# A change to a kernel

A Trainium2 kernel in raw Bass. Each change is traced through the code before it is run; then its result is given, and at the end why.

## The inputs

From the reference program:

~~~python
kernel_name = 'mk_macaron_d1_jaxref_r8_966a44'
_drawn_inputs = setup_inputs
def setup_inputs(seed: int=0):
    np.random.seed(seed)
    _w = jnp.asarray
    def _L0_attn_setup():
        import jax, jax.numpy as jnp
        import numpy as np
        HIDDEN = 256
        KEY_DIM = 256
        NUM_HEADS = 16
        EPS = 1e-05
        def rms_norm(x, w, eps=EPS):
            ms = jnp.mean(x * x, axis=-1, keepdims=True)
            return x * jax.lax.rsqrt(ms + eps) * w
        key = jax.random.key(seed)
        ks = jax.random.split(key, 6)
        bound = 1.0 / np.sqrt(HIDDEN)
        x = jax.random.normal(ks[0], (2, 256, HIDDEN), dtype=jnp.float32)
        rms_w = jnp.ones((HIDDEN,), dtype=jnp.float32)
        Wq = jax.random.uniform(ks[1], (HIDDEN, KEY_DIM), jnp.float32, -bound, bound)
        Wk = jax.random.uniform(ks[2], (HIDDEN, KEY_DIM), jnp.float32, -bound, bound)
        Wv = jax.random.uniform(ks[3], (HIDDEN, KEY_DIM), jnp.float32, -bound, bound)
        Wo = jax.random.uniform(ks[4], (KEY_DIM, HIDDEN), jnp.float32, -bound, bound)
        return {'x': x, 'rms_w': rms_w, 'Wq': Wq, 'Wk': Wk, 'Wv': Wv, 'Wo': Wo}
    _L0_attn_in = _L0_attn_setup()
    def _L0_ffn_setup():
        import jax, jax.numpy as jnp
        import numpy as np
        B, S, D, FF, E = (4, 256, 256, 1024, 2)
        key = jax.random.key(seed)
        k0, k1, k2, k3, k4 = jax.random.split(key, 5)
        s = 0.02
        return {'hidden_states': jax.random.normal(k0, (B, S, D), jnp.float32), 'gate_w': jax.random.normal(k1, (E, D), jnp.float32) * s, 'w_gate': jax.random.normal(k2, (E, FF, D), jnp.float32) * s, 'w_up': jax.random.normal(k3, (E, FF, D), jnp.float32) * s, 'w_down': jax.random.normal(k4, (E, D, FF), jnp.float32) * s}
    _L0_ffn_in = _L0_ffn_setup()
    _d = {'L0_attn_x': _L0_attn_in['x'], 'L0_attn_rms_w': _L0_attn_in['rms_w'], 'L0_attn_Wq': _L0_attn_in['Wq'], 'L0_attn_Wk': _L0_attn_in['Wk'], 'L0_attn_Wv': _L0_attn_in['Wv'], 'L0_attn_Wo': _L0_attn_in['Wo'], 'L0_ffn_gate_w': _L0_ffn_in['gate_w'], 'L0_ffn_w_gate': _L0_ffn_in['w_gate'], 'L0_ffn_w_up': _L0_ffn_in['w_up'], 'L0_ffn_w_down': _L0_ffn_in['w_down']}
    _x0 = _d['L0_attn_x']
    _d['L0_attn_x'] = jax.random.normal(jax.random.fold_in(jax.random.key(seed), 1), (8, 512, 256), dtype=_x0.dtype)
    del _x0
    return _d
def setup_inputs(seed=0):
    import zlib
    import numpy as np
    out = dict(_drawn_inputs(seed))
    spreads = {'L0_attn_rms_w': (1.0, 0.6)}
    factors = {'L0_attn_Wq': 8.0,
     'L0_attn_Wk': 8.0,
     'L0_attn_Wv': 2.836,
     'L0_attn_Wo': 2.777,
     'L0_ffn_gate_w': 5.196,
     'L0_ffn_w_gate': 3.817,
     'L0_ffn_w_up': 3.774,
     'L0_ffn_w_down': 3.773}
    for name, (base, spread) in spreads.items():
        noise = np.random.default_rng([zlib.crc32(name.encode()), seed]).standard_normal(out[name].shape)
        drawn = base * np.exp(spread * noise) if base else spread * noise
        out[name] = jnp.asarray(drawn.astype(out[name].dtype))
    for name, factor in factors.items():
        out[name] = (out[name] * factor).astype(out[name].dtype)
    return out
~~~

## The kernel

This version passes the check below. Parts that the changes do not touch are left out, as marked.

~~~python
from contextlib import ExitStack
import concourse.bass as bass
from concourse import mybir
F32 = mybir.dt.float32
F32R = mybir.dt.float32r
BF16 = mybir.dt.bfloat16
F16 = mybir.dt.float16
I32 = mybir.dt.int32
ALU = mybir.AluOpType
ACT = mybir.ActivationFunctionType
AX = mybir.AxisListType
P = 128
B, S, D = 8, 512, 256
E, FF = 2, 1024
H = 16
HD = D // H
T = S // P
# ... lines 18 to 35 stand in the diff
DE = 2 * FB * D
XSCALE = 2.0**11
H_SCALE = 2.0**-54
PASSES = [[("first", 0)], [("first", 1)], [("first", 2), ("first", 3)], [("first", 4), ("first", 5)], [("second", 0)],
# ... lines 40 to 45 left out
for batches, slots in zip(PASSES, SLOTS):
    ITEM_AT.append(ITEM_AT[-1] + len(batches))
    SLOT_AT.append(SLOT_AT[-1] + slots)
UNITS = [(n, s, q) for n, slots in enumerate(SLOTS) for s in range(slots) for q in range(2)]
# ... lines 50 to 58 stand in the diff
FIRST_LATE = min(u for u in SPARE if UNITS[u][0] >= 2)
S_FILLS = [[(0, 3, 0)], [(1, 3, 0)], [(0, 2, 0), (0, 0, 384)], [(1, 2, 0), (1, 0, 384)], [(0, 1, 0), (1, 1, 256)]]
ST_FILLS = [[(0, 0, 0)], [(1, 0, 0)], [(0, 1, 0), (0, 3, 384)], [(1, 1, 0), (1, 3, 384)], [(0, 2, 0), (1, 2, 256)]]
KINDS = len(S_FILLS)
FILLS = KINDS * PAIRS
PARTS = B * GROUPS
PROJ = [("q", 0), ("k", 0), ("v", 0), ("v", 1), ("q", 1), ("k", 1)]
NP = len(PROJ)
GU_PIECES, DOWN_PIECES = 8, 4
PIECES = GU_PIECES + DOWN_PIECES + KB
UNIT_POINTS = 6
SLOT_POINTS = 2 * UNIT_POINTS
PASS_AT = [SLOT_POINTS * at for at in SLOT_AT[:4]] + [336, 396, 462, 522, 630, 738, 798, 865]
PART_AT = 115
PART_POINTS = 21
FILL_POINTS = PART_POINTS / 10
LEAD = 33
PAIR_LAG = 9
# ... lines 77 to 83 stand in the diff
SOFTMAX_AT = 31
PV_LAG = 3
OUT_AT = [122, 123.5, 125.5, 127.5]
# ... lines 87 to 89 left out
START_AT = {("l_stats", 0): -60, ("l_stats", 1): -59.9, ("l_rstd", 0): -59.8, ("l_norm", 0): -59.7,
# ... lines 91 to 97 stand in the diff
def master():
    plan = []
    def put(at, *stage):
        plan.append((at, len(plan), stage))
# ... lines 102 to 105 left out
        for kb in range(KB):
# ... lines 107 to 113 left out
    for k, (n, i, what, b) in enumerate(ITEMS):
# ... lines 115 to 117 left out
        at = PASS_AT[n] - LEAD - PAIR_LAG * (len(PASSES[n]) - 1 - i)
# ... lines 119 to 122 left out
        for stage, part, off in ROUTE_STEPS:
# ... lines 124 to 128 left out
    for w, at in enumerate(MAX_AT):
        put(at, "w_max", w)
    for k, at in enumerate(SCALE_AT):
# ... lines 132 to 135 left out
    for b in range(B):
        first = GROUPS * b
        norm = [("stats", b, 0), ("stats", b, 1), ("rstd", b), ("norm", b), ("transpose", b, "attn", 0),
                ("transpose", b, "attn", 1)]
        for where, stage in zip(NORM_AT, norm):
            put(part_at(first, where), *stage)
# ... lines 142 to 148 stand in the diff
    for p in range(PARTS):
        put(part_at(p, QK_IN_AT[p % GROUPS]), "qk_in", p)
        for f in range(FILLS):
            put(part_at(p, f * FILL_POINTS), "scores", p, f)
            at = part_at(p, SOFTMAX_AT + (f + 0.5) * FILL_POINTS)
# ... lines 154 to 164 left out
        self.eng, self.sem, self.n = eng, sem, 0
# ... lines 166 to 169 left out
def macaron(nc, x, rms_w, gate_w, w_gate, w_up, w_down, w_attn, out):
    with ExitStack() as ctx:
        def sb(name, shape, dt):
            return ctx.enter_context(nc.sbuf_tensor(name, shape, dt))
        def bank(name):
            return ctx.enter_context(nc.psum_tensor(name, [P, S], F32))
        def sem(name):
            return ctx.enter_context(nc.semaphore(name))
# ... lines 178 to 183 left out
        x_buf = [sb(f"x_buf{n}", [P, T, D], F32) for n in range(XBUFS)]
        o_buf = sb("o_buf", [P, T, D], F32)
# ... lines 186 to 190 left out
        xt_hi = sb("xt_hi", [P, KB, S], F32R)
        xt_lo = sb("xt_lo", [P, KB, S], F32R)
# ... lines 193 to 207 stand in the diff
        ones = sb("ones", [P, P], BF16)
        ident16 = sb("ident16", [P, P], BF16)
# ... lines 210 to 212 left out
        rms_col = sb("rms_col", [P, KB], F32)
# ... lines 214 to 219 left out
        minus_mean = sb("minus_mean", [P, T], F32)
# ... lines 221 to 229 stand in the diff
        l_mean_var = sb("l_mean_var", [P, T, 2], F32)
# ... lines 231 to 242 left out
        place = [sb(f"place{n}", [P, T], I32) for n in range(ROUTES)]
# ... lines 244 to 263 stand in the diff
        small_in, x_in, x_out = sem("small_in"), sems("x_in", B), sems("x_out", B)
        max_saved, max_in = sem("max_saved"), sem("max_in")
        qk_saved, qk_loaded = sems("qk_saved", HALVES), sems("qk_loaded", GROUPS)
        zeroed, scattered, xt_loaded = sems("zeroed", 2), sem("scattered"), sem("xt_loaded")
        y_saved, gathered = sems("y_saved", 2), sem("gathered")
        const_ready, ones_ready, diff_ready = sem("const_ready"), sem("ones_ready"), sem("diff_ready")
        zero_ready, v_ones_ready = sem("zero_ready"), sem("v_ones_ready")
        w_sum_done, w_max_done, w_top_done, w_two_done, w_scale_done = (
            sem("w_sum_done"), sem("w_max_done"), sem("w_top_done"), sem("w_two_done"), sem("w_scale_done"))
        w_two_out = sem("w_two_out")
        w_hi_done, w_ready = sem("w_hi_done"), sem("w_ready")
        l_stats, l_rstd, l_xn, l_hi, l_lo = sem("l_stats"), sem("l_rstd"), sem("l_xn"), sem("l_hi"), sem("l_lo")
        l_dlogit, l_exp, l_prefix, l_pos = sem("l_dlogit"), sem("l_exp"), sem("l_prefix"), sem("l_pos")
        stats_done, rstd_done, res_scale_done = sem("stats_done"), sem("rstd_done"), sem("res_scale_done")
        xn_ready = sem("xn_ready")
        t_done, xt_hi_done, xt_lo_done = sem("t_done"), sem("xt_hi_done"), sem("xt_lo_done")
        g_done, u_done, tanh_done = sem("g_done"), sem("u_done"), sem("tanh_done")
# ... lines 281 to 291 stand in the diff
        def flat(ap):
            return ap.rearrange("p a b -> p (a b)")
# ... lines 294 to 297 left out
        raw, stage, split = [], [], []
        for e in range(E):
            for kind, w in ((0, w_gate), (1, w_up)):
# ... lines 301 to 307 stand in the diff
            for q in range(2):
# ... lines 309 to 313 left out
        for kb in range(KB):
# ... lines 315 to 321 left out
        sets = {st[1:3]: n for n, st in enumerate([st for st in order if st[0] == "transpose" and st[3] == 0])}
        free, last = {}, None
        for st in order:
# ... lines 325 to 331 stand in the diff
                        "w_scale": lambda k: (w_scale_done, k + 1)}[st[0]](*st[1:])
# ... lines 333 to 340 left out
        def up_bank(u):
            return ps_st if u in SPARE else ps_u
# ... lines 343 to 348 stand in the diff
        @block.sync
        def _(sp):
            def batch_view(ap, b):
                return ap[b].rearrange("(i p) d -> p i d", p=P)
            sp.dma_start(x_of(0)[:], batch_view(x, 0)).then_inc(x_in[0], 16)
# ... lines 354 to 358 left out
            for w in range(PIECES):
                sp.dma_start(stage[w], raw[w]).then_inc(w_in[w], 16)
                if w == GU_PIECES // 2 - 1:
                    sp.wait_ge(zero_ready, 1)
                    zero(0, range(SLOTS[0]))
                elif w == GU_PIECES + DOWN_PIECES - 1:
                    sp.dma_start(x_of(1)[:], batch_view(x, 1)).then_inc(x_in[1], 16)
            for st in order:
# ... lines 367 to 376 stand in the diff
                    sp.wait_ge(scattered, 64 * ITEM_AT[n + 1])
                    if n >= 2:
                        sp.wait_ge(u_done, 2 * SLOT_AT[n - 1])
                    sp.dma_start_transpose(x_t_of(n), x_sorted[n % 2][0:P * SLOTS[n], :]).then_inc(xt_loaded, 16)
# ... lines 381 to 383 left out
                elif what == "x_update" and ITEMS[st[1]][2] == "second":
                    k = st[1]
# ... lines 386 to 396 stand in the diff
                    p = st[1]
                    b, r = p // GROUPS, p % GROUPS
# ... lines 399 to 424 stand in the diff
        def _(pool):
            link = Links(pool, pool_link)
# ... lines 427 to 440 left out
            link(pool.affine_select(out=mask_s[:], in_=mask_s[:], compare_op=ALU.is_ge,
# ... lines 442 to 448 stand in the diff
                what = st[0]
# ... lines 450 to 493 left out
                elif what == "rstd":
# ... lines 495 to 504 left out
                    pool.tensor_scalar(res_scale[:], scales[:, 0], 1.0, None,
                                       ALU.add).then_inc(res_scale_done, 1)
# ... lines 507 to 514 stand in the diff
                    for c in (slice(0, S // 2), slice(S // 2, S)):
                        pool.tensor_tensor(h_lo[:, u % 2, c], hid[:, u % 2, c], h_hi[:, u % 2, c],
                                           ALU.subtract).then_inc(h_lo_done, 1)
# ... lines 518 to 523 left out
        def _(act):
            for st in order:
                what = st[0]
                if what == "w_max" and st[1] >= GU_PIECES:
                    w = st[1]
                    act.wait_ge(w_in[w], 16)
                    if w > GU_PIECES:
                        act.wait_ge(w_sum_done, w - GU_PIECES)
                    act.activation(flat(hid[:]), stage[w], ACT.Abs,
                                   accum_out=w_max[:, w:w + 1]).then_inc(w_sum_done, 1)
# ... lines 534 to 545 stand in the diff
                    if n:
# ... lines 547 to 591 left out
                elif what == "norm":
# ... lines 593 to 599 stand in the diff
                        ins = act.activation(xn[:, i, :], x_of(b)[:, i, :], ACT.Identity,
                                             bias=shifts[:, 1, i:i + 1], scale=scales[:, 1, i:i + 1])
                    ins.then_inc(xn_ready, 1)
                elif what == "transpose":
# ... lines 604 to 608 left out
                    scale = rms_col[:, kb:kb + 1] if kind == "attn" else 1.0
                    act.activation(xt_hi[:, kb, :], ps_m[:], ACT.Copy, scale=scale).then_inc(xt_hi_done, 1)
                elif what == "proj":
# ... lines 612 to 614 left out
                    if kind == "v":
# ... lines 616 to 619 left out
                        act.activation(v_parts[b % 2][:, 2 * g:2 * g + 2, :, 0:HD],
                                       ps_m[:].rearrange("p (i h d) -> p i h d", i=2, h=H),
                                       ACT.Copy).then_inc(part1_done, 1)
                    else:
                        if g:
                            act.wait_ge(qk_saved[0], 32 * (b + 1))
# ... lines 626 to 658 stand in the diff
            dve.wait_ge(small_in, 32)
            dve.tensor_tensor(w_diff[:], o_buf[:, 0, :], o_buf[:, 1, :], ALU.subtract).then_inc(diff_ready, 1)
            dve.wait_ge(diff_ready, 1)
            for st in order:
                what = st[0]
                if what == "w_max" and st[1] < GU_PIECES:
                    w = st[1]
                    dve.wait_ge(w_in[w], 16)
                    ins = dve.tensor_reduce(w_max[:, w:w + 1], stage[w], AX.X, ALU.max, apply_absolute_value=True)
                    if w == GU_PIECES - 1:
                        link(ins)
# ... lines 670 to 682 stand in the diff
                    dve.tensor_copy(w_two16[:], w_two[:].bitcast(F32)).then_inc(w_two_done, 1)
                    dve.wait_ge(w_two_out, k + 1)
                    ins = dve.tensor_copy(w_scale[:, k], ps_m[:, 0:2])
                    if k == 0:
                        link(ins)
                        dve.tensor_scalar(y_scale[:], w_scale[:, 0, 0:1], w_scale[:, 0, 0:1], H_SCALE * 2.0**24,
                                          ALU.mult, ALU.mult)
                        ins = dve.tensor_scalar(g_scale[:], w_scale[:, 0, 1:2], 0.5 / XSCALE, None, ALU.mult)
# ... lines 691 to 698 stand in the diff
                    dve.wait_ge(w_hi_done, w + 1)
                    if w < GU_PIECES + DOWN_PIECES:
                        ins = dve.scalar_tensor_tensor(out=split[w][1], in0=stage[w],
# ... lines 702 to 708 stand in the diff
                    kind, b = ITEMS[n][2:]
# ... lines 710 to 806 left out
                elif what == "proj":
                    b, m = st[1:]
# ... lines 809 to 838 stand in the diff
                    h = 2 * (f // KINDS)
                    if f % KINDS == KINDS - 1:
                        ins = dve.tensor_reduce(row_min[:, p % 2, h:h + 2, 1], ps_s[:].rearrange("p (h n) -> p h n", h=2),
                                                AX.X, ALU.min)
                    else:
                        for hh, i, at in S_FILLS[f % KINDS]:
                            ins = dve.tensor_reduce(row_min[:, p % 2, h + hh, i:i + 1], ps_s[:, at:at + P * (i + 1)],
                                                    AX.X, ALU.min)
                    ins.then_inc(max_done, 1)
                elif what == "max_parts":
                    p = st[1]
                    dve.wait_ge(max_done, FILLS * (p + 1))
# ... lines 851 to 858 stand in the diff
                                      ALU.subtract).then_inc(max_parts_done, 1)
                elif what == "p_lo" and st[2] % KINDS < KINDS - 1:
                    f = FILLS * st[1] + st[2]
                    dve.wait_ge(exp_done, f + 1)
                    dve.tensor_tensor(p_lo[:, f % 4], p_f32[:, f % 3], p_hi[:, f % 4],
                                      ALU.subtract).then_inc(lo_done, 1)
                elif what == "o_norm":
                    p, r = st[1:]
                    b = p // GROUPS
                    pair = PAIRS * p + r
# ... lines 869 to 877 stand in the diff
                    dve.tensor_tensor(o_buf[:, :, at:at + 2 * HD].rearrange("p i (h d) -> p h i d", h=2), o_sum[:],
                                      recip[:].unsqueeze(3).to_broadcast([P, 2, T, HD]),
                                      ALU.mult).then_inc(o_normed, 1)
                elif what == "out_proj":
                    b, g = st[1:]
                    dve.wait_ge(wo_done, 2 * b + g + 1)
                    dve.tensor_tensor(flat(x_of(b)[:, 2 * g:2 * g + 2, :]), ps_m[:],
                                      flat(x_of(b)[:, 2 * g:2 * g + 2, :]), ALU.add).then_inc(x_c_ready, 1)
        @block.tensor
        def _(pe):
# ... lines 888 to 896 left out
            def gate_up(u, kind, part, kb, f):
                n, s, _ = UNITS[u]
                at = w_at(kind, part, kb, f * P)
# ... lines 900 to 910 left out
            for st in order:
# ... lines 912 to 997 left out
                elif what == "proj":
# ... lines 999 to 1004 left out
                    if kind == "v":
                        for t in range(2):
                            cols = slice((2 * g + t) * P, (2 * g + t + 1) * P)
# ... lines 1008 to 1011 left out
                    else:
                        at = (WQ if kind == "q" else WK) + g * P
# ... lines 1014 to 1016 left out
                elif what == "scores":
                    p, f = st[1:]
                    if f == 0:
                        pe.wait_ge(qk_loaded[p % GROUPS], 192 * (p // GROUPS + 1))
                    if FILLS * p + f:
                        pe.wait_ge(max_done, FILLS * p + f)
                    else:
                        pe.wait_ge(gated, LAST_EARLY + 1)
# ... lines 1025 to 1031 stand in the diff
                    ins.then_inc(s_done, 1)
# ... lines 1033 to 1053 stand in the diff
                elif what == "pv":
                    p, f = st[1:]
                    b, n = p // GROUPS, FILLS * p + f
                    pe.wait_ge(*lo_of(n))
# ... lines 1058 to 1064 stand in the diff
                            for part in (p_hi, p_lo):
                                ins = pe.matmul(ps_o[n // KINDS % 2][:, hh, i, :],
                                                part[:, n % 4, at + (i - j) * P:at + (i - j + 1) * P],
                                                v_parts[b % 2][:, j, h, :],
# ... lines 1069 to 1071 left out
                elif what == "out_proj":
# ... lines 1073 to 1075 left out
                    for t in range(2):
                        i = 2 * g + t
                        cols = slice(i * P, (i + 1) * P)
# ... lines 1079 to 1083 left out
def kernel(L0_attn_x, L0_attn_rms_w, L0_attn_Wq, L0_attn_Wk, L0_attn_Wv, L0_attn_Wo, L0_ffn_gate_w,
# ... lines 1085 to 1092 left out
    attn = np.concatenate([np.asarray(w) for w in (L0_attn_Wq, L0_attn_Wk, L0_attn_Wv, L0_attn_Wo)], axis=1)
# ... lines 1094 to 1103 left out
    args = [nc.dram_tensor(n, a.shape, mybir.dt.from_np(a.dtype), kind="ExternalInput").ap()
            for n, a in arrays.items()]
    args.append(nc.dram_tensor("out", (B, S, D), F32, kind="ExternalOutput").ap())
# ... lines 1107 to 1109 left out
~~~

## The check

Each version is built for the chip and then run in the instruction-level simulator with its race detector on. The run must end, and the outputs must be finite and agree with the reference within bounds. A version can fail by a data race, a semaphore race, a deadlock, NaN or inf, wrong values, a read of memory that it has not written, or a refusal by the build. The simulator fills memory that was never written with NaN and refuses most reads of bytes that still belong to an earlier tile.

## Change 1, to the kernel above

~~~diff
--- before.py
+++ after.py
@@ -18,18 +18,20 @@
 KB = D // P
 FB = FF // P
 EPS = 1e-5
-QSCALE = -1.0 / 16.0
 HUGE = 3e38
-TWO_ONES = 1.0 + 0x3F80 / 2**23
-QPART = [0, 1, 2, 0, 1, 0]
-KPART = [0, 0, 0, 1, 1, 2]
+QPART = [0, 1, 0]
+KPART = [0, 0, 1]
 ROWS = HD * len(QPART)
-VW = 3 * HD + 1
+MAX_ROWS = 3
+HEAD_AT = P // 2
+VW = 2 * HD + 1
 HALVES = 2
 HH = H // HALVES
 GROUPS = 4
 HG = H // GROUPS
 PAIRS = HG // 2
+ATTN_EXP = 5
+MAX_SCALE = 2.0**15
 WQ, WK, WV, WO = 0, D, 2 * D, 3 * D
 QF = FB // 2
 WE = 2 * 2 * KB * FF
@@ -50,9 +52,9 @@
 MAX_SLOTS = max(SLOTS)
 PLACES = MAX_SLOTS * P
 MAX_COUNT = 2**10
-XBUFS = 6
+XBUFS = B
 ROUTES = 4
-ONES_UNIT = 19
+ONES_UNIT = 8
 SPARE = [u for u, (n, s, q) in enumerate(UNITS)
          if q == 1 and n in (0, 1, len(PASSES) - 1) and (n, s) != (1, SLOTS[1] - 1)]
 LAST_EARLY = max(u for u in SPARE if UNITS[u][0] < 2)
@@ -77,7 +79,7 @@
 NORM_AT = [-40, -39.5, -38.5, -36, -34, -32.4]
 RESIDUAL_AT = -33
 PROJ_AT = [-30.7, -28.2, -25.7, -23.2, -20.7, -18.2]
-REST_LAG = 1.7
+STORE_LAG = 1.0
 QK_IN_AT = [-22, -16, -14, -14]
 MAX_PARTS_AT = 21.5
 ROW_MAX_AT = 24
@@ -91,7 +93,7 @@
             ("l_split", 0): -59.6, ("l_dlogit", 0): -56.5, ("l_exp", 0): -56.4, ("l_prefix", 0): -55.9,
             ("l_pos", 0): -55.8, ("l_coef", 0): 20, ("l_scatter", 0): -55, ("l_load", 0): -54}
 MAX_AT = [-59, -58, -57, -56, -55, -54, -53, -52, -51.2, -51, -46.8, -46.6]
-SCALE_AT = [-50.5, 3.9]
+SCALE_AT = [-50.5, 3.9, 23]
 SPLIT_AT = [-50, -49, -48, -47, -46, 1.2, 2.2, 4, 5, 7, 13, 15, 26, 28]
 def part_at(p, point):
     return PART_AT + PART_POINTS * p + point
@@ -142,7 +144,7 @@
         put(part_at(first, RESIDUAL_AT), "residual", b)
         for m in range(NP):
             put(part_at(first, PROJ_AT[m]), "proj", b, m)
-            put(part_at(first, PROJ_AT[m] + REST_LAG), "proj_rest", b, m)
+            put(part_at(first, PROJ_AT[m] + STORE_LAG), "qk_store", b, m)
         out = [("transpose", b, "o", 0), ("transpose", b, "o", 1), ("out_proj", b, 0), ("out_proj", b, 1)]
         for where, stage in zip(OUT_AT, out):
             put(part_at(first, where), *stage)
@@ -193,15 +195,14 @@
         hid = sb("hid", [P, 2, S], F32)
         h_hi = sb("h_hi", [P, 2, S], F16)
         h_lo = sb("h_lo", [P, 2, S], BF16)
-        qt = sb("qt", [P, H, S], BF16)
-        kt = sb("kt", [P, H, S], BF16)
-        v_parts = [sb(f"v_parts{n}", [P, T, H, VW], BF16) for n in range(2)]
-        area = sb("area", [P, 12 * S], F32)
+        qt = sb("qt", [P, H // 2, S], F16)
+        kt = sb("kt", [P, H // 2, S], F16)
+        v_parts = [sb(f"v_parts{n}", [P, T, H, VW], F16) for n in range(2)]
+        area = sb("area", [P, 11 * S], F32)
         xn = area[:, 0:T * D].rearrange("p (i d) -> p i d", i=T)
-        rest = area[:, 0:2 * S].rearrange("p (r n) -> p r n", r=2)
-        qk_parts = area[:, 2 * S:5 * S].bitcast(BF16).rearrange("p (c r n) -> p c r n", c=2, r=3)
-        p_f32 = area[:, 5 * S:8 * S].rearrange("p (r n) -> p r n", r=3)
-        p_f16 = area[:, 8 * S:12 * S].bitcast(F16).rearrange("p (k r n) -> p k r n", k=2, r=4)
+        qk_parts = area[:, 2 * S:4 * S].bitcast(F16).rearrange("p (c r n) -> p c r n", c=2, r=2)
+        p_f32 = area[:, 4 * S:7 * S].rearrange("p (r n) -> p r n", r=3)
+        p_f16 = area[:, 7 * S:11 * S].bitcast(F16).rearrange("p (k r n) -> p k r n", k=2, r=4)
         p_hi, p_lo = p_f16[:, 0], p_f16[:, 1]
         ident = sb("ident", [P, P], F32)
         upper = sb("upper", [P, P], BF16)
@@ -221,9 +222,9 @@
         res_scale = sb("res_scale", [P, T], F32)
         tmp_pool = sb("tmp_pool", [P, 2, T], F32)
         row_min = sb("row_min", [P, 2, HG, T], F32)
-        max_parts = sb("max_parts", [P, 3, HG * T], BF16)
+        max_parts = sb("max_parts", [P, MAX_ROWS, HG * T], F16)
         max_rest = sb("max_rest", [P, HG * T], F32)
-        max_rows = sb("max_rows", [3 * HG * T, P], BF16)
+        max_rows = sb("max_rows", [MAX_ROWS * HG * T, P], F16)
         o_sum = sb("o_sum", [P, 2, T, HD], F32)
         recip = sb("recip", [P, 2, T], F32)
         l_bn6 = sb("l_bn6", [P, T, 6], F32)
@@ -244,20 +245,23 @@
         coef = [sb(f"coef{n}", [P, T], F32) for n in range(ROUTES)]
         low_count = [sb(f"low_count{n}", [1, 1], I32) for n in range(3)]
         w_max = sb("w_max", [P, GU_PIECES + DOWN_PIECES], F32)
-        w_max1 = sb("w_max1", [P, 2], F32)
+        w_max1 = sb("w_max1", [P, 3], F32)
+        wa_max = sb("wa_max", [P, KB], F32)
+        rms_abs = sb("rms_abs", [P, KB], F32)
         w_top = sb("w_top", [1, 1], F32)
         w_exp = sb("w_exp", [1, 2], I32)
         w_two = sb("w_two", [1, 2], I32)
         w_two16 = sb("w_two16", [1, 2], BF16)
-        w_scale = sb("w_scale", [P, 2, 2], F32)
+        w_scale = sb("w_scale", [P, 3, 2], F32)
         g_scale = sb("g_scale", [P, 1], F32)
         y_scale = sb("y_scale", [P, 1], F32)
+        s_scale = sb("s_scale", [P, 1], F32)
         ps_g, ps_u, ps_y = bank("ps_g"), bank("ps_u"), bank("ps_y")
         ps_s, ps_st, ps_m = bank("ps_s"), bank("ps_st"), bank("ps_m")
         ps_v = [bank(f"ps_v{n}") for n in range(2)]
         ps_o = [v[:, 0:2 * T * VW].rearrange("p (h i c) -> p h i c", h=2, i=T) for v in ps_v]
-        qk_scratch = nc.dram_tensor("qk_scratch", [2 * HALVES, 3, HH, HD, S], BF16, kind="Internal").ap()
-        max_scratch = nc.dram_tensor("max_scratch", [GROUPS, 3 * HG * T, P], BF16, kind="Internal").ap()
+        qk_scratch = nc.dram_tensor("qk_scratch", [2 * HALVES, 2, HH, HD, S], F16, kind="Internal").ap()
+        max_scratch = nc.dram_tensor("max_scratch", [GROUPS, MAX_ROWS * HG * T, P], F16, kind="Internal").ap()
         x_sorted = [nc.dram_tensor(f"x_sorted{n}", [PLACES, 2 * D], F16, kind="Internal").ap() for n in range(2)]
         y_sorted = [nc.dram_tensor(f"y_sorted{n}", [PLACES, D], F32, kind="Internal").ap() for n in range(2)]
         w_in = sems("w_in", PIECES)
@@ -281,11 +285,11 @@
         gated, h_done = sem("gated"), sem("h_done")
         h_hi_done, h_lo_done = sem("h_hi_done"), sem("h_lo_done")
         down_done, y_copied, x_updated = sem("down_done"), sem("y_copied"), sem("x_updated")
-        proj_done, part1_done, rest_done, part2_done, part3_done = (
-            sem("proj_done"), sem("part1_done"), sem("rest_done"), sem("part2_done"), sem("part3_done"))
+        proj_done, part1_done, part2_done = sem("proj_done"), sem("part1_done"), sem("part2_done")
         s_done, max_done, max_parts_done, mt_done, max_rows_done = (
             sem("s_done"), sem("max_done"), sem("max_parts_done"), sem("mt_done"), sem("max_rows_done"))
         st_done, exp_done, pv_done = sem("st_done"), sem("exp_done"), sem("pv_done")
+        s_scale_done = sem("s_scale_done")
         lo_done, lo_pool_done = sem("lo_done"), sem("lo_pool_done")
         o_summed, o_normed, wo_done, x_c_ready = sem("o_summed"), sem("o_normed"), sem("wo_done"), sem("x_c_ready")
         dve_link, pool_link = sem("dve_link"), sem("pool_link")
@@ -301,7 +305,10 @@
                 for kb in range(KB):
                     n = 2 * kind + kb
                     raw.append(w[:, e, kb, :])
-                    stage.append(flat((qt, kt)[e][:, 4 * n:4 * n + 4, :].bitcast(F32)))
+                    if e == 0:
+                        stage.append(flat((qt, kt)[kind][:, 4 * kb:4 * kb + 4, :].bitcast(F32)))
+                    else:
+                        stage.append(flat(x_buf[(2, 5, 6, 7)[n]][:]))
                     split.append([w16[:, e * WE + w_at(kind, part, kb, 0):e * WE + w_at(kind, part, kb, FF)]
                                   for part in range(2)])
         for e in range(E):
@@ -325,7 +332,7 @@
             if st[0] in ("transpose", "proj", "out_proj", "row_max", "l_prefix", "w_scale"):
                 free[st] = last
                 last = {"transpose": lambda b, kind, kb: (xt_lo_done, 2 * sets[b, kind] + kb + 1),
-                        "proj": lambda b, m: (rest_done, NP * b + m + 1),
+                        "proj": lambda b, m: (part2_done, NP * b + m + 1),
                         "out_proj": lambda b, g: (x_c_ready, 2 * b + g + 1),
                         "row_max": lambda p: (max_rows_done, p + 1),
                         "l_prefix": lambda k, part: (l_pos, k + 1),
@@ -343,6 +350,9 @@
         def bank_user(u):
             same = [v for v in range(max(u - 2, 0), u) if (v in SPARE) == (u in SPARE)]
             return same[-1] if same else None
+        def head(h, rows):
+            at = HEAD_AT * (h % 2)
+            return slice(at, at + rows), h // 2
         def x_t_of(n):
             return x_t[n % 2][:, 0:2 * KB * P * SLOTS[n]].rearrange("p (c t) -> p c t", c=2 * KB)
         block = ctx.enter_context(nc.Block())
@@ -367,10 +377,7 @@
                 what = st[0]
                 if what == "x_load":
                     b = st[1]
-                    if b >= XBUFS:
-                        sp.wait_ge(x_out[b - XBUFS], 16)
-                    elif b >= 3:
-                        sp.wait_ge(w_ready, PIECES)
+                    sp.wait_ge(w_ready, PIECES)
                     sp.dma_start(x_of(b)[:], batch_view(x, b)).then_inc(x_in[b], 16)
                 elif what == "l_load":
                     n = st[1]
@@ -386,11 +393,11 @@
                     b = ITEMS[k][3]
                     sp.wait_ge(x_updated, k + 1)
                     sp.dma_start(batch_view(out, b), x_of(b)[:]).then_inc(x_out[b], 16)
-                elif what == "proj_rest" and PROJ[st[2]][0] != "v":
+                elif what == "qk_store" and PROJ[st[2]][0] != "v":
                     b, m = st[1:]
                     kind, g = PROJ[m]
                     c = "qk".index(kind)
-                    sp.wait_ge(part3_done, NP * b + m + 1)
+                    sp.wait_ge(part2_done, NP * b + m + 1)
                     sp.dma_start(qk_scratch[2 * g + c].rearrange("r h d t -> (h d) r t"),
                                  qk_parts[:, c]).then_inc(qk_saved[g], 16)
                 elif what == "qk_in":
@@ -399,26 +406,29 @@
                     g = r * HALVES // GROUPS
                     sp.wait_ge(qk_saved[g], 32 * (b + 1))
                     if b == 0:
-                        sp.wait_ge(w_ready, PIECES)
+                        sp.wait_ge(ones_ready, 2)
                     else:
                         sp.wait_ge(st_done, FILLS * (p - GROUPS + 1))
-                    to = slice(HG * r, HG * r + HG)
+                    to = slice(PAIRS * r, PAIRS * r + PAIRS)
                     of = slice(HG * r - HH * g, HG * r - HH * g + HG)
-                    for n in range(len(QPART)):
-                        rows = slice(HD * n, HD * n + HD)
-                        sp.dma_start(qt[rows, to, :], qk_scratch[2 * g, QPART[n], of].rearrange(
-                            "h d t -> d h t")).then_inc(qk_loaded[r], 16)
-                        sp.dma_start(kt[rows, to, :], qk_scratch[2 * g + 1, KPART[n], of].rearrange(
-                            "h d t -> d h t")).then_inc(qk_loaded[r], 16)
+                    for hh in range(2):
+                        for n in range(len(QPART)):
+                            rows = slice(HEAD_AT * hh + HD * n, HEAD_AT * hh + HD * n + HD)
+                            sp.dma_start(qt[rows, to, :], qk_scratch[2 * g, QPART[n], of].rearrange(
+                                "(h two) d t -> two d h t", two=2)[hh]).then_inc(qk_loaded[r], 16)
+                            sp.dma_start(kt[rows, to, :], qk_scratch[2 * g + 1, KPART[n], of].rearrange(
+                                "(h two) d t -> two d h t", two=2)[hh]).then_inc(qk_loaded[r], 16)
                 elif what == "row_max":
                     p = st[1]
                     g = p % GROUPS
-                    heads = slice(HG * g, HG * g + HG)
+                    to = slice(PAIRS * g, PAIRS * g + PAIRS)
                     sp.wait_ge(max_rows_done, p + 1)
                     sp.dma_start(max_scratch[g], max_rows[:]).then_inc(max_saved, 16)
                     sp.wait_ge(max_saved, 16 * (p + 1))
-                    sp.dma_start(qt[ROWS:ROWS + 3, heads].rearrange("r h t -> r (h t)"),
-                                 max_scratch[g].rearrange("(r n) s -> r (n s)", r=3)).then_inc(max_in, 16)
+                    for hh in range(2):
+                        at = HEAD_AT * hh + ROWS
+                        sp.dma_start(qt[at:at + MAX_ROWS, to, :], max_scratch[g].rearrange(
+                            "(r h two i) s -> two r h (i s)", r=MAX_ROWS, two=2, i=T)[hh]).then_inc(max_in, 16)
             for b in range(B):
                 sp.wait_ge(x_out[b], 16)
         @block.gpsimd
@@ -442,7 +452,7 @@
                                     fill=HUGE, base=0, pattern=[[-1, P]], channel_multiplier=1))
             for n in range(2):
                 pool.memset(sel0[n][:], 0.0)
-                pool.memset(v_parts[n][:, :, :, 3 * HD:], 1.0).then_inc(v_ones_ready, 1)
+                pool.memset(v_parts[n][:, :, :, 2 * HD:], 1.0).then_inc(v_ones_ready, 1)
             pool.memset(minus_half[:], -0.5).then_inc(const_ready, 1)
             pool.wait_ge(const_ready, 1)
             for st in order:
@@ -507,8 +517,9 @@
                 elif what == "ones":
                     pool.wait_ge(w_ready, GU_PIECES)
                     pool.wait_ge(h_lo_done, 2 * ONES_UNIT + 2)
-                    pool.memset(kt[ROWS:ROWS + 3].bitcast(F32), TWO_ONES).then_inc(ones_ready, 1)
-                    pool.wait_ge(ones_ready, 1)
+                    for n, at in enumerate((HEAD_AT // 2, HEAD_AT + HEAD_AT // 2)):
+                        pool.memset(kt[at:at + HEAD_AT // 2], MAX_SCALE).then_inc(ones_ready, 1)
+                        pool.wait_ge(ones_ready, n + 1)
                 elif what == "h_split":
                     u = st[1]
                     pool.wait_ge(h_hi_done, u + 1)
@@ -534,12 +545,15 @@
                 elif what == "w_split":
                     w = st[1]
                     act.wait_ge(w_in[w], 16)
-                    scale = 1.0
-                    if w < GU_PIECES + DOWN_PIECES:
-                        of = w // GU_PIECES
-                        act.wait_ge(w_scale_done, of + 1)
-                        scale = w_scale[:, of, 0:1]
-                    act.activation(split[w][0], stage[w], ACT.Copy, scale=scale).then_inc(w_hi_done, 1)
+                    of = 2 if w >= GU_PIECES + DOWN_PIECES else w // GU_PIECES
+                    act.wait_ge(w_scale_done, of + 1)
+                    if of < 2:
+                        ins = act.activation(split[w][0], stage[w], ACT.Copy, scale=w_scale[:, of, 0:1])
+                    else:
+                        for inv, cols in enumerate((slice(0, WO), slice(WO, WO + D))):
+                            ins = act.activation(split[w][0][:, cols], stage[w][:, cols], ACT.Copy,
+                                                 scale=w_scale[:, of, inv:inv + 1])
+                    ins.then_inc(w_hi_done, 1)
                 elif what == "l_norm":
                     n = st[1]
                     act.wait_ge(l_rstd, n + 1)
@@ -593,7 +607,7 @@
                     b = st[1]
                     act.wait_ge(rstd_done, b + 1)
                     if b:
-                        act.wait_ge(part3_done, NP * b)
+                        act.wait_ge(t_done, 2 * sets[b - 1, "attn"] + 2)
                     else:
                         act.wait_ge(w_ready, GU_PIECES + DOWN_PIECES)
                     for i in range(T):
@@ -626,33 +640,24 @@
                         elif b:
                             act.wait_ge(qk_saved[1], 32 * b)
                         act.activation(qk_parts[:, "qk".index(kind), 0, :], ps_m[:], ACT.Copy,
-                                       scale=QSCALE if kind == "q" else 1.0).then_inc(part1_done, 1)
-                elif what == "proj_rest":
-                    b, m = st[1:]
-                    kind, g = PROJ[m]
-                    act.wait_ge(rest_done, NP * b + m + 1)
-                    if kind == "v":
-                        act.activation(v_parts[b % 2][:, 2 * g:2 * g + 2, :, HD:2 * HD],
-                                       rest[:, m % 2, :].rearrange("p (i h d) -> p i h d", i=2, h=H),
-                                       ACT.Copy).then_inc(part2_done, 1)
-                    else:
-                        act.activation(qk_parts[:, "qk".index(kind), 1, :], rest[:, m % 2, :],
-                                       ACT.Copy).then_inc(part2_done, 1)
+                                       scale=-1.0 if kind == "q" else 1.0).then_inc(part1_done, 1)
                 elif what == "row_max":
                     p = st[1]
                     act.wait_ge(mt_done, p + 1)
                     if p:
                         act.wait_ge(max_saved, 16 * p)
-                    act.activation(max_rows[:], ps_m[0:3 * HG * T, 0:P], ACT.Copy).then_inc(max_rows_done, 1)
+                    act.activation(max_rows[:], ps_m[0:MAX_ROWS * HG * T, 0:P], ACT.Copy).then_inc(max_rows_done, 1)
                 elif what == "exp":
                     f = FILLS * st[1] + st[2]
                     act.wait_ge(st_done, f + 1)
+                    if f == 0:
+                        act.wait_ge(s_scale_done, 1)
                     if f >= 3:
                         act.wait_ge(*lo_of(f - 3))
                     if f >= 4:
                         act.wait_ge(pv_done, f - 3)
-                    act.activation(p_f32[:, f % 3], ps_st[:], ACT.Exp, scale=-1.0)
-                    act.activation(p_hi[:, f % 4], ps_st[:], ACT.Exp, scale=-1.0).then_inc(exp_done, 1)
+                    act.activation(p_f32[:, f % 3], ps_st[:], ACT.Exp, scale=s_scale[:])
+                    act.activation(p_hi[:, f % 4], ps_st[:], ACT.Exp, scale=s_scale[:]).then_inc(exp_done, 1)
         @block.vector
         def _(dve):
             link = Links(dve, dve_link)
@@ -670,13 +675,25 @@
                         dve.tensor_reduce(w_max1[:, 0:1], w_max[:, 0:GU_PIECES], AX.X, ALU.max).then_inc(w_max_done, 1)
                 elif what == "w_scale":
                     k = st[1]
-                    if k:
+                    if k == 1:
                         dve.wait_ge(w_sum_done, DOWN_PIECES)
                         dve.tensor_reduce(w_max1[:, 1:2], w_max[:, GU_PIECES:], AX.X, ALU.max).then_inc(w_max_done, 1)
+                    elif k == 2:
+                        dve.scalar_tensor_tensor(out=rms_abs[:], in0=rms_col[:], scalar=-1.0, in1=rms_col[:],
+                                                 op0=ALU.mult, op1=ALU.max)
+                        for kb in range(KB):
+                            w = GU_PIECES + DOWN_PIECES + kb
+                            dve.wait_ge(w_in[w], 16)
+                            ins = dve.tensor_reduce(wa_max[:, kb:kb + 1], stage[w][:, 0:WO], AX.X, ALU.max,
+                                                    apply_absolute_value=True)
+                        link(ins)
+                        link(dve.tensor_tensor(wa_max[:], wa_max[:], rms_abs[:], ALU.mult))
+                        dve.tensor_reduce(w_max1[:, 2:3], wa_max[:], AX.X, ALU.max).then_inc(w_max_done, 1)
                     dve.wait_ge(w_top_done, k + 1)
                     link(dve.tensor_reduce(w_top[:], ps_m[0:1, 0:P], AX.X, ALU.max))
                     link(dve.tensor_scalar(w_exp[:, 0:1], w_top[:].bitcast(I32), 23, None, ALU.logical_shift_right))
-                    link(dve.tensor_scalar(w_exp[:, 0:1], w_exp[:, 0:1], -1, 268, ALU.mult, ALU.add))
+                    link(dve.tensor_scalar(w_exp[:, 0:1], w_exp[:, 0:1], -1, 253 + (ATTN_EXP if k == 2 else 15),
+                                           ALU.mult, ALU.add))
                     link(dve.tensor_scalar(w_exp[:, 0:1], w_exp[:, 0:1], 240, None, ALU.min))
                     link(dve.tensor_scalar(w_exp[:, 1:2], w_exp[:, 0:1], -1, 254, ALU.mult, ALU.add))
                     link(dve.tensor_scalar(w_two[:], w_exp[:], 23, None, ALU.logical_shift_left))
@@ -691,8 +708,12 @@
                         ins.then_inc(w_scale_done, 1)
                     else:
                         ins.then_inc(w_scale_done, 1)
-                        dve.wait_ge(w_scale_done, 2)
-                        link(dve.tensor_scalar(y_scale[:], y_scale[:], w_scale[:, 1, 0:1], None, ALU.mult))
+                        dve.wait_ge(w_scale_done, k + 1)
+                        if k == 1:
+                            link(dve.tensor_scalar(y_scale[:], y_scale[:], w_scale[:, 1, 0:1], None, ALU.mult))
+                        else:
+                            dve.tensor_scalar(s_scale[:], w_scale[:, 2, 1:2], w_scale[:, 2, 1:2], -1.0 / 16.0,
+                                              ALU.mult, ALU.mult).then_inc(s_scale_done, 1)
                     dve.wait_ge(w_scale_done, k + 1)
                 elif what == "w_split":
                     w = st[1]
@@ -702,7 +723,11 @@
                                                        scalar=w_scale[:, w // GU_PIECES, 0:1],
                                                        in1=split[w][0], op0=ALU.mult, op1=ALU.subtract)
                     else:
-                        ins = dve.tensor_tensor(split[w][1], stage[w], split[w][0].bitcast(F32), ALU.subtract)
+                        for inv, cols in enumerate((slice(0, WO), slice(WO, WO + D))):
+                            ins = dve.scalar_tensor_tensor(out=split[w][1][:, cols], in0=stage[w][:, cols],
+                                                           scalar=w_scale[:, 2, inv:inv + 1],
+                                                           in1=split[w][0][:, cols].bitcast(F32), op0=ALU.mult,
+                                                           op1=ALU.subtract)
                     ins.then_inc(w_ready, 1)
                 elif what == "l_stats":
                     n, part = st[1:]
@@ -809,30 +834,15 @@
                     kind, g = PROJ[m]
                     dve.wait_ge(part1_done, NP * b + m + 1)
                     if kind == "v":
-                        ins = dve.tensor_tensor(
-                            rest[:, m % 2, :].rearrange("p (i h d) -> p i h d", i=2, h=H),
-                            ps_m[:].rearrange("p (i h d) -> p i h d", i=2, h=H),
-                            v_parts[b % 2][:, 2 * g:2 * g + 2, :, 0:HD], ALU.subtract)
-                    else:
-                        ins = dve.scalar_tensor_tensor(out=rest[:, m % 2, :], in0=ps_m[:],
-                                                       scalar=QSCALE if kind == "q" else 1.0,
-                                                       in1=qk_parts[:, "qk".index(kind), 0, :], op0=ALU.mult,
-                                                       op1=ALU.subtract)
-                    ins.then_inc(rest_done, 1)
-                elif what == "proj_rest":
-                    b, m = st[1:]
-                    kind, g = PROJ[m]
-                    dve.wait_ge(part2_done, NP * b + m + 1)
-                    if kind == "v":
-                        ins = dve.tensor_tensor(
-                            v_parts[b % 2][:, 2 * g:2 * g + 2, :, 2 * HD:3 * HD],
-                            rest[:, m % 2, :].rearrange("p (i h d) -> p i h d", i=2, h=H),
-                            v_parts[b % 2][:, 2 * g:2 * g + 2, :, HD:2 * HD], ALU.subtract)
+                        ins = dve.tensor_tensor(v_parts[b % 2][:, 2 * g:2 * g + 2, :, HD:2 * HD],
+                                                ps_m[:].rearrange("p (i h d) -> p i h d", i=2, h=H),
+                                                v_parts[b % 2][:, 2 * g:2 * g + 2, :, 0:HD], ALU.subtract)
                     else:
                         c = "qk".index(kind)
-                        ins = dve.tensor_tensor(qk_parts[:, c, 2, :], rest[:, m % 2, :],
-                                                qk_parts[:, c, 1, :], ALU.subtract)
-                    ins.then_inc(part3_done, 1)
+                        ins = dve.scalar_tensor_tensor(out=qk_parts[:, c, 1, :], in0=ps_m[:],
+                                                       scalar=-1.0 if kind == "q" else 1.0, in1=qk_parts[:, c, 0, :],
+                                                       op0=ALU.mult, op1=ALU.subtract)
+                    ins.then_inc(part2_done, 1)
                 elif what == "scores":
                     p, f = st[1:]
                     dve.wait_ge(s_done, FILLS * p + f + 1)
@@ -851,8 +861,8 @@
                     if p:
                         dve.wait_ge(mt_done, p)
                     minima = row_min[:, p % 2].rearrange("p h i -> p (h i)")
-                    link(dve.tensor_scalar(max_parts[:, 0, :], minima, -1.0, None, ALU.mult))
-                    link(dve.scalar_tensor_tensor(out=max_rest[:], in0=minima, scalar=-1.0, in1=max_parts[:, 0, :],
+                    link(dve.tensor_scalar(max_parts[:, 0, :], minima, -1.0 / MAX_SCALE, None, ALU.mult))
+                    link(dve.scalar_tensor_tensor(out=max_rest[:], in0=minima, scalar=-1.0 / MAX_SCALE, in1=max_parts[:, 0, :],
                                                   op0=ALU.mult, op1=ALU.subtract))
                     link(dve.tensor_copy(max_parts[:, 1, :], max_rest[:]))
                     dve.tensor_tensor(max_parts[:, 2, :], max_rest[:], max_parts[:, 1, :],
@@ -869,9 +879,9 @@
                     dve.wait_ge(pv_done, KINDS * (pair + 1))
                     if p % GROUPS == 0 and r == 0 and b:
                         dve.wait_ge(t_done, 2 * sets[b - 1, "o"] + 2)
-                    dve.tensor_reduce(o_sum[:], ps_o[pair % 2][:, :, :, 0:3 * HD].rearrange("p h i (r d) -> p h i d r", r=3),
+                    dve.tensor_reduce(o_sum[:], ps_o[pair % 2][:, :, :, 0:2 * HD].rearrange("p h i (r d) -> p h i d r", r=2),
                                       AX.X, ALU.add)
-                    ins = dve.reciprocal(recip[:], ps_o[pair % 2][:, :, :, 3 * HD])
+                    ins = dve.reciprocal(recip[:], ps_o[pair % 2][:, :, :, 2 * HD])
                     ins.then_inc(o_summed, 1)
                     dve.wait_ge(o_summed, pair + 1)
                     at = HD * (HG * (p % GROUPS) + 2 * r)
@@ -1025,7 +1035,8 @@
                     for n, (hh, i, at) in enumerate(S_FILLS[f % KINDS]):
                         h = HG * (p % GROUPS) + 2 * (f // KINDS) + hh
                         keys = P * (i + 1)
-                        pe.matmul(ps_s[:, at:at + keys], qt[0:ROWS, h, i * P:keys], kt[0:ROWS, h, 0:keys],
+                        rows, pair = head(h, ROWS)
+                        pe.matmul(ps_s[:, at:at + keys], qt[rows, pair, i * P:keys], kt[rows, pair, 0:keys],
                                   start=n == 0, stop=False, skip_group_check=True)
                         ins = pe.matmul(ps_s[:, at + i * P:at + keys], ident16[:], mask_s[:], start=False, stop=True,
                                         skip_group_check=True)
@@ -1033,21 +1044,21 @@
                 elif what == "row_max":
                     p = st[1]
                     pe.wait_ge(max_parts_done, p + 1)
-                    pe.matmul(ps_m[0:3 * HG * T, 0:P], max_parts[:].rearrange("p r n -> p (r n)"), ident16[:],
+                    pe.matmul(ps_m[0:MAX_ROWS * HG * T, 0:P], max_parts[:].rearrange("p r n -> p (r n)"), ident16[:],
                               start=True, stop=True).then_inc(mt_done, 1)
                 elif what == "scores_t":
                     p, f = st[1:]
                     if f == 0:
-                        pe.wait_ge(max_in, 16 * (p + 1))
+                        pe.wait_ge(max_in, 32 * (p + 1))
                         if p == 0:
-                            pe.wait_ge(ones_ready, 1)
                             pe.wait_ge(h_done, LAST_EARLY + 1)
                     if FILLS * p + f:
                         pe.wait_ge(exp_done, FILLS * p + f)
                     for n, (hh, j, at) in enumerate(ST_FILLS[f % KINDS]):
                         h = HG * (p % GROUPS) + 2 * (f // KINDS) + hh
-                        pe.matmul(ps_st[:, at:at + S - P * j], kt[0:ROWS + 3, h, j * P:(j + 1) * P],
-                                  qt[0:ROWS + 3, h, j * P:S], start=n == 0, stop=False, skip_group_check=True)
+                        rows, pair = head(h, ROWS + MAX_ROWS)
+                        pe.matmul(ps_st[:, at:at + S - P * j], kt[rows, pair, j * P:(j + 1) * P],
+                                  qt[rows, pair, j * P:S], start=n == 0, stop=False, skip_group_check=True)
                         ins = pe.matmul(ps_st[:, at:at + P], ident16[:], mask_t[:], start=False, stop=True,
                                         skip_group_check=True)
                     ins.then_inc(st_done, 1)
@@ -1058,7 +1069,7 @@
                     if f % KINDS == 0 and n >= 2 * KINDS:
                         pe.wait_ge(o_summed, n // KINDS - 1)
                     if f == 0 and p % GROUPS == 0:
-                        pe.wait_ge(part3_done, NP * b + 4)
+                        pe.wait_ge(part2_done, NP * b + 4)
                     for hh, j, at in ST_FILLS[f % KINDS]:
                         h = HG * (p % GROUPS) + 2 * (f // KINDS) + hh
                         for i in range(j, T):
~~~

### Trace

1. Inventory, in diff order.
- Constants: ROWS 96→48, VW 49→33, heads paired at partitions 0/64, XBUFS 8, ONES_UNIT 8, a third SCALE_AT.
- Plan: `proj_rest` becomes `qk_store`.
- Buffers: `qt`/`kt` [P,8,512] F16, `v_parts` F16, `area` 11S, `rest` gone. `max_parts`/`max_rows` F16, new `wa_max`, `rms_abs`, `s_scale`, `w_scale` [P,3,2].
- DRAM scratch F16, `qk_scratch` in two parts.
- Semaphores: `rest_done`, `part3_done` removed, `s_scale_done` added.
- Staging: gate/up of e=0 in `qt`/`kt`, of e=1 in `x_buf` 2,5,6,7.
- SP: `x_load` wait, `qk_store`, `qk_in`, `row_max`.
- Pool: ones column at 2*HD, `ones` memsets.
- ACT: `w_split`, `norm` wait, `proj` scale, `exp` scale.
- DVE: `w_scale` k=2, `w_split`, `proj`, `max_parts`, `o_norm`.
- PE: `head(...)` slices, `max_in` 32 per part.

2. Space and views. `qt`+`kt` shrink by 16384 bytes, the two `v_parts` by 4096, `area` by 2048; two more `x_buf` add 8192, so the total falls. In `area`: `xn` 0..2S, `qk_parts` 2S..4S (2·2·512 F16 = 2S words), `p_f32` 4S..7S, `p_f16` 7S..11S. They are disjoint and end exactly at 11S.

3. Staging. `qt[:, 4*kb:4*kb+4, :]` is 2048 F16 = 1024 F32 = FF, and one `x_buf` is also 1024 F32. Could an x load overwrite staged weights? Every `x_load` stage now does `sp.wait_ge(w_ready, PIECES)`, which is 14 splits; batches 0 and 1 load outside that branch and their buffers are not in the list. The down and attention staging lines are left out. The list skips 3 and 4, and nothing printed puts two pieces in one buffer. The old `x_out` wait guarded slot reuse, and with XBUFS = 8 no slot is reused.

4. Could that wait block SP for ever? The last split is planned at 28 and reads pieces whose DMAs SP issued before its stage loop. Pass 2 needs batch 2 much later. The x_load positions are in left-out lines; no printed line forms a cycle.

5. `ones`. Pool waits `w_ready` 8, so the e=0 pieces in `kt` have been read by DVE, and by ACT through `w_hi_done`. It then fills partitions 32..63 and 96..127 with 32768, finite in F16, at legal starts. Rows 32..47 and 96..111 must later hold K data. `qk_in` for b=0 waits `ones_ready` 2, after both memsets, so loads follow the fill. For `qt`, the same chain shows that pieces 0..7 are split. The K=51 product reads rows 48..50 and 112..114, all written. Pool's own wait is `h_lo_done` 18, from unit 8; its plan line is not printed, and p=0's `qk_in` is planned at 93, long after unit 8.

6. `qk_in` shapes. `of` gives [4,16,512], and "(h two) d t -> two d h t" indexed by hh gives [16,2,512]. The destination is 16 partitions by 2 pairs by 512. Head 4r+2h+two lands at pair 2r+h, half two, matching `head`. Increments are 2·3·2·16 = 192 per part, equal to PE's unchanged 192. QPART/KPART give hi·hi, lo·hi, hi·lo.

7. Row maxima. 48 rows order as (r, h, two, i); the rearrange yields [3,2,512] per half, written at 48 and 112. Could `max_in` mix parts? PE waits 32(p+1) at `scores_t` near 31 of part p. SP issues part p+1's DMAs only after `max_rows_done`, hence after PE's `row_max` p+1, planned near 45. PE passes the earlier wait first. The WAR on `qt` for later batches is held by the `st_done` wait in `qk_in`, earlier on SP.

8. Scratch reuse. For half 1, batch b's r=3 load is waited by PE at `scores` point 63 of its batch. The next batch's q1 projection is at 84−20.7 = 63.3, later on PE; its store waits `part2_done`. The reuse is ordered, narrowly in plan points but certainly by queue order.

9. Removed waits. `norm` lost `part3_done`, which protected `rest` over `xn`; `rest` is gone. The remaining hazard is PE reading `xn` of b−1, closed by `t_done` 2·sets+2. ps_m after a projection is freed by `part2_done`, incremented by DVE, which reads last after waiting `part1_done`.

10. `w_scale` k=2. `rms_abs` is written, then two reduces, then `link(ins)` on the last. The Trainium skill says VectorE is strict FIFO and warns that same-engine read-after-write needs a semaphore; the link waits for the last reduce, behind the other writes. The product is linked before the final reduce, and that reduce increments `w_max_done`. Is `rms_col` loaded? DVE waited `small_in` 32 at its start; the DMA list is left out. PE's stage is also left out, taking column k by its existing pattern. `s_scale` is read from `w_scale[:,2,1:2]` after `w_scale_done` 3, and `exp` waits `s_scale_done`. ACT and DVE splits at 26 and 28 follow the scale at 23.

11. Values. Exponents are 258−e and its complement 254−(258−e), so Q, K and V grow by s and Wo by 1/s. The scores carry s², undone by −inv²/16, and V's s cancels with Wo. The largest weight times rms lies in 16..32. For weights near 2.7 with rms, s=8, Q has deviation about 53 and its peak is hundreds, below 65504. Scores reach perhaps 1e5; divided by 32768 that is a few units, so three F16 parts leave an error near 1e-3 scaled, or 1e-6 after the scale. The ones rows multiply 32768 back. Masked entries give exp of a huge negative, 0. Two F16 parts keep about 22 bits of Q, K and V.

12. PE row tiles. Fill 4 writes ps_s from rows 0..47 and then 64..111. The Trainium skill's PSUM page says two TensorE writes from different row tiles into one bank collide. Between them comes the `ident16` matmul over all 128 rows, which shares rows with both, so the half-height ones never run side by side. In `scores_t` the order is the same, and between fills stand `max_done`/`exp_done` waits.

13. PV. ps_o uses 2·4·33 = 264 words; `o_norm` reduces 2·HD and takes column 32 as the sum, which Pool set to 1.0. Mixed 16-bit operands with F32 output match the previous F16·BF16 use.

14. Weighing. No printed line yields a certain fault. The riskiest new access is the K loads into rows 32..47 over the memset, closed by `sp.wait_ge(ones_ready, 2)`. The remaining risk lies in unseen plan and staging lines. The forecast is a pass.

Verdict before the run: it passes the check (chance of passing: 80 in 100).

### Result

The version failed with a data race.

~~~text
PsumBankConflict: PSUM bank conflict (core 0): PE WRITE(ps_s) and the earlier PE WRITE(ps_s) both use PSUM bank 3, partitions 0-31, and nothing orders them: the earlier instruction is PE instruction #1335 and engine PE is only synchronized with PE instructions through #1310. PSUM collision: two Tensor Engine matmuls from different row tiles (stationary operands at SBUF partitions 0 and 64, tiling mode 64x128) write the same PSUM bank quadrant (partitions 0-127 and 0-127) without ordering. The PE array runs different row tiles of one tiling mode concurrently; on trn2 this is NRT error 1004 (PSUM_COLLISION) at 4 or more fp32 columns per matmul and silently wrong sums at 1-2 columns.
Prior Instruction I-13818 :  PE Matmult wait:S[max_done]>=4 out=[dt.float32@ps_s_set:[[512, 128], [1, 256]]] in=[dt.float16@kt_set:[[4096, 48], [1, 256]], dt.float16@qt_set+128:[[4096, 48], [1, 128]]] start_tensor_calc=True stop_tensor_calc=False tile_size=(64, 128) tile_position=(0, 0) 
Current Instruction I-13820 :  PE Matmult out=[dt.float32@ps_s_set+256:[[512, 128], [1, 256]]] in=[dt.float16@kt_set+262144:[[4096, 48], [1, 256]], dt.float16@qt_set+262272:[[4096, 48], [1, 128]]] start_tensor_calc=False stop_tensor_calc=False tile_size=(64, 128) tile_position=(64, 0) 
~~~

## Trying a fix

The message names PE instructions I-13818 and I-13820, both writing `ps_s`. The wait `max_done` >= 4 marks fill 4 of part 0, `[(0, 1, 0), (1, 1, 256)]`. `head(h, ROWS)` puts the even head at partitions 0..47 and the odd one at 64..111, hence row tiles 0 and 64 of mode 64x128. Both outputs cover all partitions of one bank. `start=n == 0` and queue order do not wait for completion, and the `ident16` matmul between them carries no semaphore, so step 12's exclusion of overlap is no ordering. PE is synchronized only through #1310, the earlier fills. The slicing by `head` set this off. `ST_FILLS` fill 4 repeats it in `ps_st`. One repair is to wait for the first head's last matmul before the second head; other fills use one head and are ordered by `max_done` or `exp_done`.

~~~diff
--- before.py
+++ after.py
@@ -291,4 +291,5 @@
         st_done, exp_done, pv_done = sem("st_done"), sem("exp_done"), sem("pv_done")
         s_scale_done = sem("s_scale_done")
+        s_half_done, st_half_done = sem("s_half_done"), sem("st_half_done")
         lo_done, lo_pool_done = sem("lo_done"), sem("lo_pool_done")
         o_summed, o_normed, wo_done, x_c_ready = sem("o_summed"), sem("o_normed"), sem("wo_done"), sem("x_c_ready")
@@ -1034,4 +1035,7 @@
                         pe.wait_ge(gated, LAST_EARLY + 1)
                     for n, (hh, i, at) in enumerate(S_FILLS[f % KINDS]):
+                        if n and f % KINDS == KINDS - 1:
+                            ins.then_inc(s_half_done, 1)
+                            pe.wait_ge(s_half_done, PAIRS * p + f // KINDS + 1)
                         h = HG * (p % GROUPS) + 2 * (f // KINDS) + hh
                         keys = P * (i + 1)
@@ -1056,4 +1060,7 @@
                         pe.wait_ge(exp_done, FILLS * p + f)
                     for n, (hh, j, at) in enumerate(ST_FILLS[f % KINDS]):
+                        if n and f % KINDS == KINDS - 1:
+                            ins.then_inc(st_half_done, 1)
+                            pe.wait_ge(st_half_done, PAIRS * p + f // KINDS + 1)
                         h = HG * (p % GROUPS) + 2 * (f // KINDS) + hh
                         rows, pair = head(h, ROWS + MAX_ROWS)
~~~

The first head's mask matmul now increments a semaphore that PE awaits before the second head, so both earlier writes are complete when the row tile changes. Each pair has one such increment, giving counts `PAIRS * p + f // KINDS + 1`, and each later increment follows the previous wait. The two semaphores bring the total to one above the original kernel's. The remaining risk is a second fault in later parts, or precision of the F16 parts; a pass is more likely. Chance of passing: 80 in 100.

The patched version passed the check.

The pass confirms that waiting for the first head's last matmul removes the conflict that was reported. It was not run on a chip. The patch cures the fault: each wait stands where the row tile changes inside a fill. The `ps_st` wait was not tested alone. The paired head layout and the F16 parts stay.

## Why change 1 failed

The Trainium skill's PSUM page gives the rule: different row tiles may not write one bank at the same time, and software must order them. It measured error 1004 for such writes into one bank and quadrant at four or more fp32 columns per matmul; these two write 256 columns each. Before the change `qt[0:ROWS, ...]` and `kt[0:ROWS, ...]` started every head at partition 0, so all score products used one row tile. Whether a full-height matmul between the two tiles prevents the harm on a chip is unclear here.

The trace in hindsight. Step 12 went wrong. It found the exact place and the right rule, then closed it with "shares rows with both, so the half-height ones never run side by side". That an intervening full-height matmul orders two row tiles was assumed. The PSUM page leaves the ordering to software, and nothing printed gives that matmul the force of a wait.

The failing version has `pe.wait_ge(max_done, FILLS * p + f)` once before the inner loop, and no wait inside it. Walking the two entries of the last fill through `head`, and asking at each change of start partition which wait stands there, would have shown the gap. The sentence "In `scores_t` the order is the same" carried the assumption over to `ps_st`. Its remark on waits between fills holds, and it is why the patched version needs a wait only inside the last fill of each pair.

Step 14 then named the K loads over the memset of `kt` as the riskiest new access and dropped the row tiles. Step 13 calls the PV operands mixed, but after the change `p_hi`, `p_lo` and `v_parts` are all F16; this has no part in the fault.

To carry over. When a change moves matmul operands to another start partition, list the row tile of every matmul that writes each PSUM bank, and ask for a real wait or an explicit drain between two different row tiles of one tiling mode that write the same quadrant of a bank; a full-height matmul between them is neither to this checker.
